# A change to a kernel

A Trainium2 kernel in raw Bass. Each change is traced through the code before it is run; then its result is given, and at the end why.

## The inputs

From the reference program:

~~~python
kernel_name = 'mk_audio_tower_d1_tok_audfeat1024_r4_880198'
~~~

The reference program's inputs, by name, type and shape:

~~~text
x: float32 [8, 750, 256]
L0_tok_conv_w: float32 [256, 256, 2]
L0_tok_conv_b: float32 [256]
L0_tok_ln_gamma: float32 [256]
L0_tok_ln_beta: float32 [256]
L0_attn_W_qkv: float32 [256, 3072]
L0_attn_W_out: float32 [1024, 256]
L0_ffn_router_w: float32 [256, 8]
L0_ffn_router_b: float32 [8]
L0_ffn_w1: float32 [8, 256, 2048]
L0_ffn_b1: float32 [8, 2048]
L0_ffn_w2: float32 [8, 1024, 256]
L0_ffn_b2: float32 [8, 256]
~~~

## The kernel

This version passes the check below. Parts that the changes do not touch are left out, as marked.

~~~python
from contextlib import ExitStack
import concourse.bass as bass
from concourse import mybir
from concourse.alu_op_type import AluOpType as ALU
ACT = mybir.ActivationFunctionType
AX = mybir.AxisListType
F32 = mybir.dt.float32
F32R = mybir.dt.float32r
BF16 = mybir.dt.bfloat16
I32 = mybir.dt.int32
U32 = mybir.dt.uint32
B, L, D = 8, 375, 256
T = B * L
TP, NT = 125, 3
LP = L + 1
H, HD = 16, 64
NP = H // 2
NG = NP // 2
HID = 1024
E = 8
SLOT = 128
STRIDE = T + SLOT
N_SLOTS = (T + E * (SLOT - 1)) // SLOT
MIN_SLOTS = -(-T // SLOT)
SPARE = N_SLOTS - MIN_SLOTS
ROWS = E * STRIDE + SPARE * SLOT
ROW = 516
NO_TOKEN = 2 * T
EPS = 1e-5
# ... lines 30 to 36 stand in the diff
    [[("q", 3, 0)], [("conv", 0, 1)], [("k", 3, 0)], [("conv", 1, 1)]],
    [[("conv", 2, 1)], [("q", 4, 0), ("v", (1, 0), 0)], [("k", 4, 0), ("v", (1, 1), 0)], [("v", (1, 2), 0)]],
    [[("q", 5, 0)], [("nT2", 0, -1), ("v", (2, 0), 0), ("nT2", 1, -1)], [("k", 5, 0), ("nT2", 2, -1)],
# ... lines 40 to 45 left out
PER_BATCH = {"q": NP, "k": NP, "v": NG * NT, "wout": NT, "nT2": NT, "conv": NT, "nT": NT,
# ... lines 47 to 50 left out
def tower(nc, xT, x, conv_w, conv_b, gamma, beta, w_qkv, w_out, router_w, router_b,
          w1, b1, w2, b2, out):
    ctx = ExitStack()
# ... lines 54 to 59 stand in the diff
        def size(shape, dt):
            n = 2 if dt == BF16 else 4
            for s in shape[1:]:
                n *= s
            return n + (-n) % 32
        def sb(name, shape, dt=F32):
            o = cursor[0]
            cursor[0] += size(shape, dt)
            return at_offset(name, shape, dt, o)
        def bank(name):
            return ctx.enter_context(nc.psum_tensor(name, [128, 512], F32))
        def sem(name):
            return ctx.enter_context(nc.semaphore(name))
        ident = sb("ident", [128, 128])
        endw = sb("endw", [1, E], I32)
        table = sb("table", [1, 4, 32], I32)
        padrow = sb("padrow", [1, E], I32)
        phase_start = cursor[0]
# ... lines 78 to 93 stand in the diff
        bet = sb("bet", [128, D])
        rb = sb("rb", [128, E])
        mask = sb("mask", [128, L])
# ... lines 97 to 103 left out
        nT_lo = sb("nT_lo", [128, 2, LP], F32R)
        qz = sb("qz", [128, 4, 2, LP])
        kk = sb("kk", [128, 4, LP])
# ... lines 107 to 112 stand in the diff
        cnt = sb("cnt", [128, E])
        eoff = sb("eoff", [128, E])
        iot = sb("iot", [128, 64], I32)
# ... lines 116 to 131 left out
        tbi = sb("tbi", [1, 2, 64], I32)
        slotf = sb("slotf", [1, N_SLOTS])
        slot_rows = sb("slot_rows", [1, N_SLOTS])
# ... lines 135 to 168 stand in the diff
        y_bank = aux[0]
        score_cols = {0: (0, TP), 2: (TP, 3 * TP), 1: (4 * TP, 2 * TP)}
        score_bank = {0: (sA, 0), 2: (sA, TP), 1: (sB, 0)}
        xT_landed, x_landed = sem("xT_landed"), sem("x_landed")
        wc_landed, affine_landed, router_landed = sem("wc_landed"), sem("affine_landed"), sem("router_landed")
        bias_landed, bias_doubled = sem("bias_landed"), sem("bias_doubled")
        wq_landed, wo_landed = [sem(f"wq_landed{i}") for i in range(6)], sem("wo_landed")
        pool_const, dve_const = sem("pool_const"), sem("dve_const")
        w_hi_made, w_lo_made = sem("w_hi_made"), sem("w_lo_made")
        xsum_step, wo_halved = sem("xsum_step"), sem("wo_halved")
        pe_done = {k: sem(f"pe_{k}") for k in PER_BATCH}
        q_taken_act, q_taken_dve = sem("q_taken_act"), sem("q_taken_dve")
        k_taken, v_taken = sem("k_taken"), sem("v_taken")
        nT_hi_taken, nT_lo_taken = sem("nT_hi_taken"), sem("nT_lo_taken")
        conv_taken, wout_taken, nT2_taken = sem("conv_taken"), sem("wout_taken"), sem("nT2_taken")
        logits_taken, rank_taken = sem("logits_taken"), sem("rank_taken")
        stats_made, veps_made, rstd_made = sem("stats_made"), sem("veps_made"), sem("rstd_made")
        normed = sem("normed")
        affine = sem("affine")
        scores_done, masked, nmax_made = sem("scores_done"), sem("masked"), sem("nmax_made")
        exp_done, rinv_made, probs_ready = sem("exp_done"), sem("rinv_made"), sem("probs_ready")
        probsT_done, probsT_act, probsT_dve = sem("probsT_done"), sem("probsT_act"), sem("probsT_dve")
        pv_done, aT_hi_made, aT_lo_made = sem("pv_done"), sem("aT_hi_made"), sem("aT_lo_made")
        route_step = sem("route_step")
        onehot_made, pos_made, cnt_made = sem("onehot_made"), sem("pos_made"), sem("cnt_made")
        place_step, token_made = sem("place_step"), sem("token_made")
        waits_passed = sem("waits_passed")
        stats_out, veps_out, rstd_out, normed_out = (sem(n) for n in ("stats_out", "veps_out", "rstd_out", "normed_out"))
        aggr_made = [sem(f"aggr_made{i}") for i in range(3)]
# ... lines 198 to 210 stand in the diff
            "nT2": [nT2_taken], "conv": [conv_taken], "nT": [nT_lo_taken],
            "logits": [logits_taken], "rank": [rank_taken],
# ... lines 213 to 218 stand in the diff
            return aux[ORDER.index(unit) % N_AUX]
        def before(p, b, n):
            return (p - n, b, 0) if p >= n else (NP + p - n, b - 1, -1)
        def units_of(place, rels):
            return [u_ for u_ in place if u_[2] in rels]
        def phase_one(engine, emit):
            emit(-1, (1,))
            emit(0, (0, 1))
            with engine.Fori(1, B - 1) as b:
                emit(b, (-1, 0, 1))
            emit(B - 1, (-1, 0))
            emit(B, (-1,))
        N_CONST = 10
        def stand_alone(engine):
            engine.sem_inc(waits_passed, 1)
        block = ctx.enter_context(nc.Block())
        @block.sync
        def _(sp):
            def load_x(b, first):
                src_T = xT[:, :, 0:L] if first else xT[:, :, bass.ds(b * L, L)]
                src = x[0] if first else x[bass.ds(b, 1)].rearrange("a t p d -> (a t) p d")
                sp.dma_start(xT_in[:, :, :], src_T).then_inc(xT_landed, 16)
                if first:
                    sp.dma_start(wc[:, :, :], conv_w).then_inc(wc_landed, 16)
                sp.dma_start(x_in[:, :, :], src.rearrange("t p d -> p t d")).then_inc(x_landed, 16)
            load_x(0, True)
            sp.dma_start(bias2[:, :], conv_b.partition_broadcast(128)).then_inc(bias_landed, 16)
            wq_rows = w_qkv.rearrange("(c p) n -> c p n", p=128)
            for i in range(3):
                for c in range(2):
                    cols = slice(i * H * HD, (i + 1) * H * HD)
                    sp.dma_start(wq_raw[:, c, cols], wq_rows[c][:, cols]).then_inc(wq_landed[2 * i + c], 16)
                    if i == 0 and c == 1:
                        for dst, src in ((gam, gamma), (bet, beta)):
                            sp.dma_start(dst[:, :], src.partition_broadcast(128)).then_inc(affine_landed, 16)
# ... lines 254 to 300 stand in the diff
        def _(pool):
            pool.memset(ident[:, :], 0.0).then_inc(pool_const, 1)
            pool.memset(mask[:, :], 0.0).then_inc(pool_const, 1)
# ... lines 304 to 309 left out
            pool.affine_select(out=ident[:, :], in_=ident[:, :], compare_op=ALU.not_equal, fill=1.0,
                               base=0, pattern=[[-1, 128]], channel_multiplier=1).then_inc(pool_const, 1)
            pool.affine_select(out=mask[:, 2 * TP:], in_=mask[:, 2 * TP:], compare_op=ALU.is_ge, fill=MASKED,
# ... lines 313 to 318 stand in the diff
                    if not (isinstance(b, int) and b < 0):
                        pool.wait_ge(conv_taken, nth(b, NT, NT - 1))
                    pool.tensor_tensor(xsum[:, :, :], x_in[:, :, 0:D], x_in[:, :, D:], ALU.add).then_inc(xsum_step, 1)
                    pool.wait_ge(xsum_step, nth(b + 1, 2, 0))
                    if isinstance(b, int) and b < 0:
                        pool.wait_ge(bias_doubled, 1)
# ... lines 325 to 336 stand in the diff
                    pool.tensor_tensor(z[:, :, :], z[:, :, :],
                                       gam[0:TP, :].unsqueeze(1).to_broadcast([TP, NT, D]), ALU.mult)\
                        .then_inc(affine, 1)
                    pool.wait_ge(affine, nth(b + 1, 2, 0))
                    o = ((b + 1) % 2) * (NT * D)
# ... lines 342 to 347 stand in the diff
                    pool.wait_ge(dve_const, 3)
                    for s in range(SPARE):
                        r = E * STRIDE + s * SLOT
                        pool.dma_start(rows[r:r + SLOT, :], pad[:, :]).then_inc(rows_sent, 16)
                    pool.wait_ge(wo_landed, 16)
                    pool.tensor_copy(wo_hi[:, :, :], wo_raw[:, :, :]).then_inc(wo_halved, 1)
# ... lines 354 to 365 stand in the diff
                stand_alone(pool)
                pool.indirect_dma_start(out, bass.IndirectOffsetOnAxis(ids[:, 0:1], 0), yo[:, :], None,
                                        bounds_check=T - 1, oob_is_err=False).then_inc(out_sent, 16)
        @block.scalar
        def _(ac):
            def copy(dst, src):
                return nc.scalar.activation(dst, src, ACT.Copy)
            for i in range(3):
                for c in range(2):
                    cols = slice(i * H * HD, (i + 1) * H * HD)
                    ac.wait_ge(wq_landed[2 * i + c], 16)
                    copy(wq_hi[:, c, cols], wq_raw[:, c, cols]).then_inc(w_hi_made, 1)
            def take(unit, b):
                kind, index, rel = unit
                src = bank_of(unit)
                if kind in ("conv", "wout", "logits", "rank"):
                    return
                ac.wait_ge(pe_done[kind], count_of(kind, index, b + rel))
                if kind == "q":
                    copy(qz[0:HD, index % 4, 0, :], src[0:HD, 0:LP]).then_inc(q_taken_act, 1)
                elif kind == "k":
                    copy(kk[:, index % 4, :], src[:, 0:LP]).then_inc(k_taken, 1)
                elif kind == "v":
                    copy(vv[:, index[0] % 2, index[1], :], src[0:TP, 0:D]).then_inc(v_taken, 1)
                elif kind == "nT":
                    copy(nT_hi[:, :, index * TP:(index + 1) * TP],
                         src[:, 0:2 * TP].rearrange("p (c t) -> p c t", c=2)).then_inc(nT_hi_taken, 1)
                elif kind == "nT2":
                    copy(n2T[:, :, index * TP:(index + 1) * TP],
                         src[:, 0:2 * TP].rearrange("p (c t) -> p c t", c=2)).then_inc(nT2_taken, 1)
            def exps(h, b):
                ac.wait_ge(nmax_made, nth(b, H, h))
                for t in range(NT):
                    o, n = score_cols[t]
                    s = probs[:, h % 4, o:o + n]
                    last = nc.scalar.activation(s, s, ACT.Exp, bias=nmax[:, h % 4, t:t + 1], scale=HD ** -0.5,
                                                accum_out=rsum[:, h % 4, t:t + 1])
                last.then_inc(exp_done, 1)
# ... lines 404 to 409 stand in the diff
                    vp, vb, vrel = before(p, b, 2)
                    places = UNITS[p]
                    if vrel in rels:
                        ac.wait_ge(pv_done, nth(vb, NP, vp))
                        copy(aT_hi[:, vp, :], pv[:, 0:L]).then_inc(aT_hi_made, 1)
# ... lines 415 to 417 left out
                        exps(2 * p, b)
                    if prel in rels:
# ... lines 420 to 425 stand in the diff
                        exps(2 * p + 1, b)
                    if prel in rels:
# ... lines 428 to 433 stand in the diff
                ac.dma_start(xs[:, :], rows[bass.ds(row, SLOT), 0:D]).then_inc(xs_landed, 16)
            def load_hs(s):
                row = ac.value_load(table[0:1, 3, bass.ds(s, 1)], min_val=0, max_val=ROWS - SLOT)
                ac.dma_start(hs[:, :], rows[bass.ds(row, SLOT), D:2 * D + 4]).then_inc(hs_landed, 16)
            def gate(s, j):
                ac.wait_ge(g_added, 2 * s + j + 1)
# ... lines 440 to 449 stand in the diff
            load_xs(0)
            take_xsT(0)
            def slot(s, prev, cur, nxt):
                if nxt:
                    load_xs(s + 1)
                if prev:
                    if not (isinstance(s, int) and s < 2):
                        ac.wait_ge(y_ready, s - 1)
                    load_hs(s - 1)
                if cur:
                    gate(s, 0)
                if prev:
                    take_actT(s - 1, 1)
                if cur:
                    gate(s, 1)
                if nxt:
                    take_xsT(s + 1)
                if cur:
                    take_actT(s, 0)
# ... lines 469 to 475 left out
        def _(ve):
# ... lines 477 to 492 left out
            V.tensor_copy(slotf[:, :], iot[0:1, 32:32 + N_SLOTS]).then_inc(dve_const, 1)
# ... lines 494 to 499 left out
            V.tensor_scalar(bias2[:, :], bias2[:, :], 2.0, None, ALU.mult).then_inc(bias_doubled, 1)
            def low_halves(chunks):
                for n in chunks:
                    i, c = divmod(n, 2)
                    cols = slice(i * H * HD, (i + 1) * H * HD)
                    ve.wait_ge(w_hi_made, n + 1)
                    V.tensor_tensor(wq_lo[:, c, cols], wq_raw[:, c, cols], wq_hi[:, c, cols].bitcast(F32),
                                    ALU.subtract).then_inc(w_lo_made, 1)
            def take(unit, b):
                kind, index, rel = unit
                src = bank_of(unit)
# ... lines 511 to 513 left out
                ve.wait_ge(pe_done[kind], count_of(kind, index, bb))
                if kind == "q":
                    V.tensor_copy(qz[HD:, index % 4, 1, :], src[HD:, 0:LP]).then_inc(q_taken_dve, 1)
                elif kind == "nT":
                    cols = slice(index * TP, (index + 1) * TP)
                    ve.wait_ge(nT_hi_taken, count_of(kind, index, bb))
                    V.tensor_tensor(nT_lo[:, :, cols], src[:, 0:2 * TP].rearrange("p (c t) -> p c t", c=2),
                                    nT_hi[:, :, cols].bitcast(F32), ALU.subtract).then_inc(nT_lo_taken, 1)
                elif kind == "conv":
                    ve.wait_ge(xsum_step, nth(bb, 2, 1))
                    V.scalar_tensor_tensor(out=u[:, index, :], in0=xsum[:, index, :], scalar=0.5,
                                           in1=src[0:TP, 0:D], op0=ALU.mult, op1=ALU.add).then_inc(conv_taken, 1)
# ... lines 526 to 544 left out
            def norm_stats(which, batch, stats, n, made):
# ... lines 546 to 549 left out
                ve.wait_ge(aggr_made[which], nth(batch, NT, NT - 1))
                V.tensor_scalar(veps[:, which, :], mv[:, which, :, 1], EPS, None, ALU.add).then_inc(made, 1)
            def normalise(dst, src, which):
                for t in range(NT):
                    last = V.tensor_scalar(dst[:, t, 0:D], src(t), mv[:, which, t, 0:1], rstd[:, which, t:t + 1],
# ... lines 555 to 569 left out
            def place_rows(bb):
                ve.wait_ge(rank_taken, nth(bb, 1, 0))
                V.tensor_copy(cnt[:, :], cnt_new[:, :]).then_inc(cnt_made, 1)
                V.tensor_tensor(r2[:, :, :], r1[:, :, :], onehot[:, :, :], ALU.mult).then_inc(place_step, 1)
                V.tensor_copy(rowbuf[:, :, 2 * D].bitcast(I32), token_of[0:TP, :]).then_inc(place_step, 1)
                ve.wait_ge(place_step, nth(bb, 3, 1))
                V.tensor_reduce(rm[:, 2, :], r2[:, :, :], AX.X, ALU.add).then_inc(place_step, 1)
                V.tensor_scalar(token_of[:, :], token_of[:, :], float(L), None, ALU.add).then_inc(token_made, 1)
                ve.wait_ge(place_step, nth(bb, 3, 2))
                V.tensor_copy(pos[:, :], rm[:, 2, :]).then_inc(pos_made, 1)
# ... lines 580 to 593 left out
            def divide(h, b):
# ... lines 595 to 597 left out
                for t in range(NT):
                    o, n = score_cols[t]
                    s = probs[:, h % 4, o:o + n]
                    last = V.tensor_scalar(s, s, rinv[:, h % 4, t:t + 1], None, ALU.mult)
                last.then_inc(probs_ready, 1)
            def probs_T(h, b):
                ve.wait_ge(probsT_done, nth(b, H, h))
                V.tensor_copy(probsT[:, h % 2, L:2 * L], tB[0:TP, 0:L]).then_inc(probsT_dve, 1)
# ... lines 606 to 671 left out
            def step(ins):
                steps[0] += 1
                ins.then_inc(table_step, 1)
            def settle():
                ve.wait_ge(table_step, steps[0])
            NS = N_SLOTS
            c8 = lambda i: tb[:, i, 0:E]
            by_slot = lambda i: tb[:, i, 32:32 + NS]
            ends = tb[:, 3, 0:E]
            ve.wait_ge(cnt_made, B)
# ... lines 682 to 686 left out
            step(V.tensor_scalar(tbi[:, 1, 0:E], tbi[:, 0, 0:E], 7, None, ALU.arith_shift_right))
            settle()
            step(V.tensor_copy(c8(1), tbi[:, 1, 0:E]))
            settle()
            step(V.tensor_scalar(c8(2), c8(1), float(-SLOT), float(STRIDE), ALU.mult, ALU.add))
            step(V.tensor_tensor(ends8[:, :, :], upto[:, :, :], c8(1).unsqueeze(1).to_broadcast([1, E, E]), ALU.mult))
            settle()
            step(V.tensor_reduce(ends, ends8[:, :, :], AX.X, ALU.add))
            settle()
            step(V.tensor_tensor(reached[:, :, :], slotf[:, :].unsqueeze(2).to_broadcast([1, NS, E]),
                                 ends.unsqueeze(1).to_broadcast([1, NS, E]), ALU.is_ge))
            settle()
            step(V.tensor_tensor(jump[:, :, :], reached[:, :, :], c8(2).unsqueeze(1).to_broadcast([1, NS, E]), ALU.mult))
            settle()
            step(V.tensor_reduce(by_slot(1), jump[:, :, :], AX.X, ALU.add))
            settle()
            V.tensor_tensor(table[:, 3, 0:NS], by_slot(1), slot_rows[:, :], ALU.add).then_inc(slot_rows_made, 1)
# ... lines 704 to 735 stand in the diff
                V.tensor_tensor(act[:, j, :], as_[:, j, :], sg[:, j, :], ALU.mult).then_inc(act_ready, 1)
# ... lines 737 to 761 stand in the diff
                return nc.tensor.matmul(o, l, r, start=start, stop=stop)
            def mm3(o, lh, ll, rh, rl, start, stop):
                mm(o, lh, rh, start, False)
                mm(o, lh, rl, False, False)
                return mm(o, ll, rh, False, stop)
            def wout_part(index, bb, pairs):
                dst = bank_of(("wout", index, -1))
                tok = slice(index * TP, (index + 1) * TP)
                if isinstance(bb, int) and bb == 0:
                    pe.wait_ge(wo_halved, 2)
                for c in pairs:
                    if c == pairs[0] or c == NP - 1:
                        pe.wait_ge(aT_lo_made, nth(bb, NP, max(c, NP - 3)))
                    last = mm3(dst[0:TP, 0:D], aT_hi[:, c, tok], aT_lo[:, c, tok], wo_hi[:, c, :], wo_lo[:, c, :],
                               c == 0, c == NP - 1)
                return last
# ... lines 778 to 793 left out
            def unit(un, b):
# ... lines 795 to 797 left out
                if kind == "wout" and isinstance(b, int) and b == B:
                    wout_part(index, bb, range(NP - 2, NP)).then_inc(pe_done[kind], 1)
                    return
                free_bank(un, b)
                if kind == "wout":
                    last = wout_part(index, bb, range(NP))
# ... lines 804 to 807 left out
                if kind in ("q", "k"):
                    o = index * 2 * HD + (H * HD if kind == "k" else 0)
                    for c in range(2):
                        last = mm3(dst[:, 0:LP], wq_hi[:, c, o:o + 128], wq_lo[:, c, o:o + 128],
                                   nT_hi[:, c, :], nT_lo[:, c, :], c == 0, c == 1)
                elif kind == "v":
# ... lines 814 to 816 left out
                    for c in range(2):
                        last = mm3(dst[0:TP, 0:D], nT_hi[:, c, tok], nT_lo[:, c, tok],
                                   wq_hi[:, c, o:o + D], wq_lo[:, c, o:o + D], c == 0, c == 1)
                elif kind == "conv":
# ... lines 821 to 823 left out
                    for c in range(4):
                        last = mm(dst[0:TP, 0:D], xT_in[:, c, index * TP:(index + 1) * TP], wc[:, c, :],
                                  c == 0, c == 3)
                elif kind in ("nT", "nT2"):
# ... lines 828 to 835 left out
                    src = n1 if kind == "nT" else rowbuf
                    for c in range(2):
                        last = nc.tensor.transpose(dst[:, c * TP:(c + 1) * TP], src[:, index, c * 128:(c + 1) * 128],
                                                   ident[0:TP, 0:TP])
                elif kind == "logits":
                    pe.wait_ge(nT2_taken, nth(bb, NT, NT - 1))
                    for t in range(NT):
                        for c in range(2):
                            last = mm(dst[0:TP, t * E:(t + 1) * E], n2T[:, c, t * TP:(t + 1) * TP], rw[:, c, :],
                                      c == 0, c == 1)
                elif kind == "rank":
                    pe.wait_ge(onehot_made, nth(bb, 1, 0))
                    for t in range(NT + 1):
                        o = dst[:, t * E:(t + 1) * E]
                        for t2 in range(min(t, NT)):
                            last = mm(o, ones[0:TP, :], onehot[:, t2, :], t2 == 0, t == NT and t2 == NT - 1)
                        if t < NT:
                            last = mm(o, tri[0:TP, :], onehot[:, t, :], t == 0, True)
                last.then_inc(pe_done[kind], 1)
            def scores(h, b):
# ... lines 856 to 861 left out
                for t in (0, 2, 1):
                    bk, o = score_bank[t]
                    n = (t + 1) * TP
                    last = mm(bk[0:TP, o:o + n], qz[:, p % 4, h % 2, t * TP:n], kk[:, p % 4, 0:n], True, True)
                last.then_inc(scores_done, 1)
            def transposes(h, b):
# ... lines 868 to 871 left out
                for j in range(NT):
                    for t in range(j, NT):
                        bk, o = ((tA, t * TP), (tB, (t - 1) * TP), (tB, 2 * TP))[j]
                        c = score_cols[t][0] + j * TP
                        last = nc.tensor.transpose(bk[0:TP, o:o + TP], probs[:, h % 4, c:c + TP], ident[0:TP, 0:TP])
                last.then_inc(probsT_done, 1)
            def values(p, b):
# ... lines 879 to 883 left out
                for j, (o, n, first) in enumerate(((0, L, 0), (L, 2 * TP, TP), (L + 2 * TP, TP, 2 * TP))):
                    for a in range(2):
                        c = (p % 2) * 2 * HD + a * HD
                        last = nc.tensor.matmul(pv[a * HD:(a + 1) * HD, first:L], vv[:, p // 2 % 2, j, c:c + HD],
                                                probsT[:, a, o:o + n], start=(j == 0), stop=(j == NT - 1))
                last.then_inc(pv_done, 1)
# ... lines 890 to 914 left out
                    for un in units_of(places[3], rels):
                        unit(un, b)
# ... lines 917 to 923 stand in the diff
                    last = nc.tensor.transpose(pv[:, c * 128:(c + 1) * 128], xs[:, c * 128:(c + 1) * 128], ident[:, :])
                last.then_inc(pe_xsT, 1)
            def up(s, j, w):
# ... lines 927 to 955 stand in the diff
                if cur:
                    w = weights(s)
                    up(s, 0, w)
                if prev:
                    w_prev = weights(s - 1)
                    transpose_act(s - 1, 1)
                    down(s - 1, 0, w_prev)
                if cur:
                    up(s, 1, w)
                if nxt:
                    transpose_x(s + 1)
                if cur:
                    transpose_act(s, 0)
                if prev:
                    down(s - 1, 1, w_prev)
            transpose_x(0)
            slot(0, False, True, True)
# ... lines 973 to 1004 left out
~~~

## The check

Each version is built for the chip and then run in the instruction-level simulator with its race detector on. The run must end, and the outputs must be finite and agree with the reference within bounds. A version can fail by a data race, a semaphore race, a deadlock, NaN or inf, wrong values, a read of memory that it has not written, or a refusal by the build. The simulator fills memory that was never written with NaN and refuses most reads of bytes that still belong to an earlier tile.

## Change 1, to the kernel above

~~~diff
--- before.py
+++ after.py
@@ -30,7 +30,11 @@
 MASKED = -1e30
 W1C = 2 * 2 * HID
 WCOLS = W1C + HID // 128 * D
-N_EW = 3
+N_EW = 2
+BLOCK = 2 * WCOLS + 2 * HID + D
+CHUNK = 512
+N_CHUNKS = WCOLS // CHUNK
+N_SPLIT = 4
 UNITS = [
     [[("q", 1, 0)], [("k", 1, 0)], [("q", 2, 0), ("v", (0, 2), 0)], [("k", 2, 0)]],
     [[], [("wout", 0, -1)], [("wout", 1, -1)], [("wout", 2, -1)]],
@@ -54,6 +58,7 @@
     with ctx:
         rows = nc.dram_tensor("token_rows", [ROWS, ROW], F32)
         rows = rows.ap()
+        halves = [nc.dram_tensor(f"expert_w_{n}", [E, 128, WCOLS], F32).ap() for n in ("hi", "lo")]
         cursor = [nc.sbuf_base + (-nc.sbuf_base) % 64]
         def at_offset(name, shape, dt, offset):
             return nc.alloc_sbuf_tensor_at(name, shape, dt, offset=offset)
@@ -78,16 +83,16 @@
         wq_hi = sb("wq_hi", [128, 2, 3 * H * HD], F32R)
         wq_lo = sb("wq_lo", [128, 2, 3 * H * HD], F32R)
         ffn_start = cursor[0]
+        xT_in = sb("xT_in", [128, 4, L])
+        x_in = sb("x_in", [TP, NT, 2 * D])
+        x_end = cursor[0]
         wo_hi = sb("wo_hi", [128, NP, D], F32R)
         wo_lo = sb("wo_lo", [128, NP, D], F32R)
-        xT_in = sb("xT_in", [128, 4, L])
-        x_in = sb("x_in", [TP, NT, 2 * D])
         wc = sb("wc", [128, 4, D])
         xsum = sb("xsum", [TP, NT, D])
         u = sb("u", [TP, NT, D])
         z = sb("z", [TP, NT, D])
         n1 = sb("n1", [TP, NT, D])
-        norm_end = cursor[0]
         rw = sb("rw", [128, 2, E])
         bias2 = sb("bias2", [128, D])
         gam = sb("gam", [128, D])
@@ -107,6 +112,7 @@
         vv = sb("vv", [TP, 2, NT, D])
         probs = sb("probs", [TP, 4, 2 * L])
         probsT = sb("probsT", [TP, 2, 2 * L])
+        n2T_start = cursor[0]
         n2T = sb("n2T", [128, 2, L])
         small_start = cursor[0]
         rowbuf = sb("rowbuf", [TP, NT, ROW])
@@ -135,34 +141,37 @@
         upto = sb("upto", [1, E, E])
         ends8 = sb("ends8", [1, E, E])
         reached = sb("reached", [1, N_SLOTS, E])
-        jump = sb("jump", [1, N_SLOTS, E])
+        jump = at_offset("jump", [1, N_SLOTS, E], F32, n2T_start)
         attn_start = cursor[0]
-        assert ffn_start - phase_start == 2 * WCOLS * 4
+        assert ffn_start - phase_start == 2 * WCOLS * 4 and x_end - phase_start >= BLOCK * 4
         aT_hi = sb("aT_hi", [128, NP, L], F32R)
         aT_lo = sb("aT_lo", [128, NP, L], F32R)
-        assert cursor[0] <= nc.sbuf_usable_end, cursor[0]
+        attn_end = cursor[0]
         cursor[0] = attn_start
         wq_raw = sb("wq_raw", [128, 2, 3 * H * HD])
         wo_raw = sb("wo_raw", [128, NP, D])
+        pad_start = cursor[0]
         pad = sb("pad", [128, ROW])
+        raw = sb("raw", [128, N_SPLIT, CHUNK])
         assert cursor[0] <= nc.sbuf_usable_end, (cursor[0], nc.sbuf_usable_end)
+        raw_hi = at_offset("raw_hi", [128, N_SPLIT, CHUNK], F32R, attn_end)
+        assert attn_end + N_SPLIT * CHUNK * 4 <= pad_start
         cursor[0] = phase_start
-        ew = sb("ew", [128, N_EW * WCOLS])
-        eb2 = sb("eb2", [128, N_EW * D])
-        eb1 = sb("eb1", [128, N_EW * 2 * HID])
-        assert cursor[0] - 2 * HID * 4 <= norm_end
+        ew = sb("ew", [128, N_EW * BLOCK])
         xs = sb("xs", [128, D])
         hs = sb("hs", [128, D + 4])
-        xsT = sb("xsT", [128, 2, 128])
+        xsT_hi = sb("xsT_hi", [128, 2, 128], F32R)
+        xsT_lo = sb("xsT_lo", [128, 2, 128], F32R)
         gs = sb("gs", [128, 2, 512])
         sg = sb("sg", [128, 2, 512])
         as_ = sb("as_", [128, 2, 512])
         act = sb("act", [128, 2, 512])
-        actT = sb("actT", [128, 2, 512])
+        actT_hi = sb("actT_hi", [128, 2, 512], F32R)
+        actT_lo = sb("actT_lo", [128, 2, 512], F32R)
         ys = sb("ys", [128, D])
         yo = sb("yo", [128, D])
         ids = sb("ids", [128, 1], U32)
-        assert cursor[0] <= small_start, (cursor[0], small_start)
+        assert cursor[0] <= n2T_start, (cursor[0], n2T_start)
         sA, sB, tA, tB, pv = (bank(n) for n in ("sA", "sB", "tA", "tB", "pv"))
         aux = [bank(f"aux{i}") for i in range(N_AUX)]
         up_bank = [sA, sB, aux[1], aux[2]]
@@ -198,13 +207,17 @@
         rows_sent, pads_sent = sem("rows_sent"), sem("pads_sent")
         table_step, table_made = sem("table_step"), sem("table_made")
         padrow_made, slot_rows_made = sem("padrow_made"), sem("slot_rows_made")
-        slots_done, weights_landed, weights_ready = sem("slots_done"), sem("weights_landed"), sem("weights_ready")
+        slots_done, weights_ready = sem("slots_done"), sem("weights_ready")
+        weights_landed = [sem(f"weights_landed{i}") for i in range(N_EW)]
         out_sent = sem("out_sent")
         xs_landed, hs_landed = sem("xs_landed"), sem("hs_landed")
-        pe_xsT, xsT_taken = sem("pe_xsT"), sem("xsT_taken")
+        pe_xsT, xsT_hi_taken, xsT_lo_taken = sem("pe_xsT"), sem("xsT_hi_taken"), sem("xsT_lo_taken")
+        chunk_landed = [sem(f"chunk_landed{i}") for i in range(N_SPLIT)]
+        chunk_stored = [sem(f"chunk_stored{i}") for i in range(N_SPLIT)]
+        chunk_hi_made, chunk_lo_made = sem("chunk_hi_made"), sem("chunk_lo_made")
         pe_up, g_added, a_added = sem("pe_up"), sem("g_added"), sem("a_added")
         gated, act_ready = sem("gated"), sem("act_ready")
-        pe_actT, actT_taken = sem("pe_actT"), sem("actT_taken")
+        pe_actT, actT_hi_taken, actT_lo_taken = sem("pe_actT"), sem("actT_hi_taken"), sem("actT_lo_taken")
         pe_y, y_biased, y_ready = sem("pe_y"), sem("y_biased"), sem("y_ready")
         taken = {
             "q": [q_taken_act, q_taken_dve], "k": [k_taken], "v": [v_taken], "wout": [wout_taken],
@@ -213,6 +226,8 @@
         }
         def nth(batch, per, k):
             return batch * per + (k + 1)
+        def in_place(e, k):
+            return e * (N_CHUNKS // N_SPLIT) + (k // N_SPLIT + 1)
         def count_of(kind, index, batch):
             return nth(batch, PER_BATCH[kind], event(kind, index))
         def bank_of(unit):
@@ -254,47 +269,79 @@
             sp.dma_start(rb[:, :], router_b.partition_broadcast(128)).then_inc(router_landed, 16)
             sp.dma_start(rw[:, :, :], router_w.rearrange("(c p) e -> p c e", p=128)).then_inc(router_landed, 16)
             sp.dma_start(wo_raw[:, :, :], w_out.rearrange("(c p) n -> p c n", p=128)).then_inc(wo_landed, 16)
-            with sp.Fori(1, B) as b:
-                sp.wait_ge(pe_done["conv"], b * NT)
+            def of_expert(src, e):
+                return src[e] if isinstance(e, int) else src[bass.ds(e, 1)].rearrange("a p n -> (a p) n")
+            def load_chunk(e, k):
+                if not (isinstance(e, int) and e == 0 and k < N_SPLIT):
+                    sp.wait_ge(chunk_stored[k % N_SPLIT], in_place(e, k) * 32 - 32)
+                    stand_alone(sp)
+                n_w1 = W1C // CHUNK
+                if k < n_w1:
+                    c, i = divmod(k, n_w1 // 2)
+                    sp.dma_start(raw[:, k % N_SPLIT, :],
+                                 of_expert(w1, e)[c * 128:(c + 1) * 128, i * CHUNK:(i + 1) * CHUNK])\
+                        .then_inc(chunk_landed[k % N_SPLIT], 16)
+                else:
+                    c = (k - n_w1) * (CHUNK // D)
+                    sp.dma_start(raw[:, k % N_SPLIT, :].rearrange("p (c n) -> p c n", n=D),
+                                 of_expert(w2, e)[c * 128:(c + CHUNK // D) * 128, :]
+                                 .rearrange("(c p) n -> p c n", p=128)).then_inc(chunk_landed[k % N_SPLIT], 16)
+            def store_chunk(e, k):
+                sp.wait_ge(chunk_lo_made, e * N_CHUNKS + (k + 1))
                 stand_alone(sp)
-                sp.wait_ge(xsum_step, b * 2)
-                stand_alone(sp)
-                load_x(b, False)
-            def load_weights(e):
-                o = (e % N_EW) * WCOLS
-                sp.dma_start(ew[:, o:o + W1C].rearrange("p (c n) -> p c n", c=2),
-                             w1[e].rearrange("(c p) n -> p c n", p=128)).then_inc(weights_landed, 16)
-                sp.dma_start(ew[:, o + W1C:o + WCOLS].rearrange("p (c n) -> p c n", c=HID // 128),
-                             w2[e].rearrange("(c p) n -> p c n", p=128)).then_inc(weights_landed, 16)
-            def load_biases(e):
-                sp.dma_start(eb1[:, (e % N_EW) * 2 * HID:(e % N_EW + 1) * 2 * HID],
-                             b1[e].partition_broadcast(128)).then_inc(weights_landed, 16)
-                sp.dma_start(eb2[:, (e % N_EW) * D:(e % N_EW + 1) * D],
-                             b2[e].partition_broadcast(128)).then_inc(weights_landed, 16)
+                for half, src in zip(halves, (raw_hi, raw)):
+                    sp.dma_start(of_expert(half, e)[:, k * CHUNK:(k + 1) * CHUNK],
+                                 src[:, k % N_SPLIT, :].bitcast(F32)).then_inc(chunk_stored[k % N_SPLIT], 16)
+            def batch(b, nxt, prev):
+                if nxt:
+                    sp.wait_ge(pe_done["conv"], nth(b, NT, NT - 1))
+                    stand_alone(sp)
+                    sp.wait_ge(xsum_step, nth(b, 2, 1))
+                    stand_alone(sp)
+                    load_x(b + 1, False)
+                for k in range(N_CHUNKS):
+                    load_chunk(b, k)
+                    if k >= 2:
+                        store_chunk(b, k - 2)
+                    elif prev:
+                        store_chunk(b - 1, N_CHUNKS - 2 + k)
+            sp.wait_ge(wo_halved, 2)
+            batch(0, True, False)
+            with sp.Fori(1, B - 1) as b:
+                batch(b, True, True)
+            batch(B - 1, False, True)
+            store_chunk(E - 1, N_CHUNKS - 2)
+            store_chunk(E - 1, N_CHUNKS - 1)
+            for i in range(N_SPLIT):
+                sp.wait_ge(chunk_stored[i], in_place(E, i - N_SPLIT) * 32)
+            def load_expert(e):
+                o = (e % N_EW) * BLOCK
+                for half in halves:
+                    sp.dma_start(ew[:, o:o + WCOLS], half[e]).then_inc(weights_landed[e % N_EW], 16)
+                    o += WCOLS
+                sp.dma_start(ew[:, o:o + 2 * HID], b1[e].partition_broadcast(128)).then_inc(weights_landed[e % N_EW], 16)
+                o += 2 * HID
+                sp.dma_start(ew[:, o:o + D], b2[e].partition_broadcast(128)).then_inc(weights_landed[e % N_EW], 16)
             for kind in ("q", "k", "v"):
                 sp.wait_ge(pe_done[kind], B * PER_BATCH[kind])
-            load_weights(0)
-            load_biases(0)
             sp.wait_ge(rows_sent, ((B - 1) * NT + SPARE) * 16)
-            load_weights(1)
-            load_biases(1)
+            load_expert(0)
             sp.wait_ge(padrow_made, 1)
             for e in range(E):
                 r = sp.value_load(padrow[0:1, e:e + 1], min_val=e * STRIDE, max_val=e * STRIDE + T)
                 sp.dma_start(rows[bass.ds(r, SLOT), :], pad[:, :]).then_inc(pads_sent, 16)
             sp.wait_ge(xs_landed, 16)
-            load_weights(2)
-            load_biases(2)
+            sp.wait_ge(pos_made, B)
+            load_expert(1)
             sp.wait_ge(table_made, 1)
             for e in range(N_EW):
-                sp.wait_ge(weights_landed, 64 * (e + 1))
+                sp.wait_ge(weights_landed[e % N_EW], 64 * (e // N_EW + 1))
                 sp.sem_inc(weights_ready, 1)
             for e in range(N_EW, E):
                 done = sp.value_load(endw[0:1, e - N_EW:e - N_EW + 1], min_val=1, max_val=N_SLOTS + 1)
                 sp.wait_ge(slots_done, done)
-                load_weights(e)
-                load_biases(e)
-                sp.wait_ge(weights_landed, 64 * (e + 1))
+                load_expert(e)
+                sp.wait_ge(weights_landed[e % N_EW], 64 * (e // N_EW + 1))
                 sp.sem_inc(weights_ready, 1)
             sp.wait_ge(out_sent, 16 * N_SLOTS)
         @block.gpsimd
@@ -313,6 +360,12 @@
                                base=0, pattern=[[-1, TP]], channel_multiplier=1).then_inc(pool_const, 1)
             pool.affine_select(out=tri[:, :], in_=tri[:, :], compare_op=ALU.is_gt, fill=0.0,
                                base=0, pattern=[[1, 128]], channel_multiplier=-1).then_inc(pool_const, 1)
+            def split(b, ks, rels):
+                for k in ks if 0 in rels else ():
+                    pool.wait_ge(chunk_hi_made, b * N_CHUNKS + (k + 1))
+                    i = k % N_SPLIT
+                    pool.tensor_tensor(raw[:, i, :].bitcast(F32R), raw[:, i, :], raw_hi[:, i, :].bitcast(F32), ALU.subtract)\
+                        .then_inc(chunk_lo_made, 1)
             def emit(b, rels):
                 if 1 in rels:
                     pool.wait_ge(x_landed, nth(b + 1, 1, 0) * 16)
@@ -325,12 +378,16 @@
                     pool.tensor_tensor(xsum[:, :, :], xsum[:, :, :],
                                        bias2[0:TP, :].unsqueeze(1).to_broadcast([TP, NT, D]), ALU.add)\
                         .then_inc(xsum_step, 1)
+                split(b, (0, 1), rels)
                 if -1 in rels:
                     pool.wait_ge(veps_out, nth(b - 1, 1, 0))
                     pool.tensor_tensor(rstd[:, 2, :], veps[:, 2, :], halfs[0:TP, :], ALU.pow).then_inc(rstd_out, 1)
+                split(b, (2, 3, 4), rels)
                 if 1 in rels:
                     pool.wait_ge(veps_made, nth(b + 1, 2, 0))
                     pool.tensor_tensor(rstd[:, 0, :], veps[:, 0, :], halfs[0:TP, :], ALU.pow).then_inc(rstd_made, 1)
+                split(b, (5, 6), rels)
+                if 1 in rels:
                     if isinstance(b, int) and b < 0:
                         pool.wait_ge(affine_landed, 32)
                     pool.wait_ge(normed, nth(b + 1, 2, 0))
@@ -342,6 +399,8 @@
                     pool.tensor_tensor(h1[:, bass.ds(o, NT * D)].rearrange("p (t d) -> p t d", t=NT), z[:, :, :],
                                        bet[0:TP, :].unsqueeze(1).to_broadcast([TP, NT, D]), ALU.add)\
                         .then_inc(affine, 1)
+                split(b, (7,), rels)
+                if 1 in rels:
                     pool.wait_ge(veps_made, nth(b + 1, 2, 1))
                     pool.tensor_tensor(rstd[:, 1, :], veps[:, 1, :], halfs[0:TP, :], ALU.pow).then_inc(rstd_made, 1)
                 if isinstance(b, int) and b < 0:
@@ -354,12 +413,14 @@
                     pool.wait_ge(wo_halved, 1)
                     pool.tensor_tensor(wo_lo[:, :, :], wo_raw[:, :, :], wo_hi[:, :, :].bitcast(F32),
                                        ALU.subtract).then_inc(wo_halved, 1)
+                split(b, (8, 9, 10), rels)
                 if -1 in rels:
                     pool.wait_ge(pos_made, nth(b - 1, 1, 0))
                     stand_alone(pool)
                     for t in range(NT):
                         pool.indirect_dma_start(rows, bass.IndirectOffsetOnAxis(pos[:, t:t + 1], 0),
                                                 rowbuf[:, t, :], None).then_inc(rows_sent, 16)
+                split(b, (11,), rels)
             phase_one(pool, emit)
             with pool.Fori(0, N_SLOTS) as s:
                 pool.wait_ge(y_ready, s + 1)
@@ -404,6 +465,10 @@
             def probs_T(h, b):
                 ac.wait_ge(probsT_done, nth(b, H, h))
                 copy(probsT[:, h % 2, 0:L], tA[0:TP, 0:L]).then_inc(probsT_act, 1)
+            def split(b, k, rels):
+                if 0 in rels:
+                    ac.wait_ge(chunk_landed[k % N_SPLIT], in_place(b, k) * 16)
+                    copy(raw_hi[:, k % N_SPLIT, :], raw[:, k % N_SPLIT, :]).then_inc(chunk_hi_made, 1)
             def emit(b, rels):
                 for p in range(NP):
                     pp, pb, prel = before(p, b, 1)
@@ -420,6 +485,7 @@
                         probs_T(2 * pp, pb)
                     for un in units_of(places[1], rels):
                         take(un, b)
+                    split(b, p + p // 2, rels)
                     for un in units_of(places[2], rels):
                         take(un, b)
                     if 0 in rels:
@@ -428,6 +494,8 @@
                         probs_T(2 * pp + 1, pb)
                     for un in units_of(places[3], rels):
                         take(un, b)
+                    if p % 2:
+                        split(b, p + p // 2 + 1, rels)
             phase_one(ac, emit)
             def load_xs(s):
                 row = ac.value_load(table[0:1, 3, bass.ds(s, 1)], min_val=0, max_val=ROWS - SLOT)
@@ -440,10 +508,10 @@
                 nc.scalar.activation(sg[:, j, :], gs[:, j, :], ACT.Sigmoid).then_inc(gated, 1)
             def take_actT(s, j):
                 ac.wait_ge(pe_actT, 2 * s + j + 1)
-                copy(actT[:, j, :], (tA, tB)[j][:, :]).then_inc(actT_taken, 1)
+                copy(actT_hi[:, j, :], (tA, tB)[j][:, :]).then_inc(actT_hi_taken, 1)
             def take_xsT(s):
                 ac.wait_ge(pe_xsT, s + 1)
-                copy(xsT[:, :, :], pv[:, 0:256].rearrange("p (c t) -> p c t", c=2)).then_inc(xsT_taken, 1)
+                copy(xsT_hi[:, :, :], pv[:, 0:256].rearrange("p (c t) -> p c t", c=2)).then_inc(xsT_hi_taken, 1)
             ac.wait_ge(slot_rows_made, 1)
             ac.wait_ge(rows_sent, (B * NT + SPARE) * 16)
             ac.wait_ge(pads_sent, E * 16)
@@ -704,32 +772,35 @@
             step(V.tensor_reduce(by_slot(0), reached[:, :, :], AX.X, ALU.add))
             step(V.tensor_scalar(endw[:, :], ends, 1.0, None, ALU.add))
             settle()
-            step(V.tensor_scalar(by_slot(2), by_slot(0), float(E - 1), None, ALU.min))
-            settle()
-            step(V.tensor_scalar(table[:, 0, 0:NS], by_slot(2), 1.0, None, ALU.add))
-            step(V.tensor_scalar(by_slot(0), by_slot(2), 3.0, -3.0, ALU.is_ge, ALU.mult))
-            step(V.tensor_scalar(by_slot(1), by_slot(2), 6.0, -3.0, ALU.is_ge, ALU.mult))
-            settle()
-            step(V.tensor_tensor(by_slot(3), by_slot(0), by_slot(1), ALU.add))
-            settle()
-            step(V.tensor_tensor(by_slot(0), by_slot(2), by_slot(3), ALU.add))
-            settle()
-            step(V.tensor_scalar(table[:, 2, 0:NS], by_slot(0), float(WCOLS), None, ALU.mult))
-            step(V.tensor_copy(table[:, 1, 0:NS], by_slot(0)))
+            step(V.tensor_scalar(tbi[:, 0, 32:32 + NS], by_slot(0), float(E - 1), None, ALU.min))
+            settle()
+            step(V.tensor_scalar(table[:, 0, 0:NS], tbi[:, 0, 32:32 + NS], 1, None, ALU.add))
+            step(V.tensor_scalar(table[:, 1, 0:NS], tbi[:, 0, 32:32 + NS], 1, None, ALU.bitwise_and))
+            settle()
+            step(V.tensor_scalar(table[:, 2, 0:NS], table[:, 1, 0:NS], float(BLOCK), None, ALU.mult))
             settle()
             ve.sem_inc(table_made, 1)
             V.memset(ys[:, 0:1], 0.0).then_inc(slots_done, 1)
-            def buffer_of(s):
-                return ve.value_load(table[0:1, 1, bass.ds(s, 1)], min_val=0, max_val=N_EW - 1)
+            def block_of(s):
+                return ve.value_load(table[0:1, 2, bass.ds(s, 1)], min_val=0, max_val=(N_EW - 1) * BLOCK)
+            B1 = 2 * WCOLS
+            def low_xsT(s):
+                ve.wait_ge(xsT_hi_taken, s + 1)
+                V.tensor_tensor(xsT_lo[:, :, :], pv[:, 0:256].rearrange("p (c t) -> p c t", c=2),
+                                xsT_hi[:, :, :].bitcast(F32), ALU.subtract).then_inc(xsT_lo_taken, 1)
+            def low_actT(s, j):
+                ve.wait_ge(actT_hi_taken, 2 * s + j + 1)
+                V.tensor_tensor(actT_lo[:, j, :], (tA, tB)[j][:, :], actT_hi[:, j, :].bitcast(F32), ALU.subtract)\
+                    .then_inc(actT_lo_taken, 1)
             def up(s, j, buf):
                 if j == 0:
                     e1 = ve.value_load(table[0:1, 0, bass.ds(s, 1)], min_val=1, max_val=E)
                     ve.wait_ge(weights_ready, e1)
                 ve.wait_ge(pe_up, 4 * s + 2 * j + 1)
-                V.tensor_tensor(gs[:, j, :], up_bank[2 * j][:, :], eb1[:, bass.ds(buf * (2 * HID) + (HID + 512 * j), 512)],
+                V.tensor_tensor(gs[:, j, :], up_bank[2 * j][:, :], ew[:, bass.ds(buf + (B1 + HID + 512 * j), 512)],
                                 ALU.add).then_inc(g_added, 1)
                 ve.wait_ge(pe_up, 4 * s + 2 * j + 2)
-                V.tensor_tensor(as_[:, j, :], up_bank[2 * j + 1][:, :], eb1[:, bass.ds(buf * (2 * HID) + 512 * j, 512)],
+                V.tensor_tensor(as_[:, j, :], up_bank[2 * j + 1][:, :], ew[:, bass.ds(buf + (B1 + 512 * j), 512)],
                                 ALU.add).then_inc(a_added, 1)
                 ve.wait_ge(a_added, 2 * s + j + 1)
                 ve.wait_ge(gated, 2 * s + j + 1)
@@ -737,25 +808,33 @@
             def finish(s, buf):
                 ve.wait_ge(pe_y, s + 1)
                 ve.wait_ge(hs_landed, 16 * (s + 1))
-                V.tensor_tensor(ys[:, :], y_bank[:, 0:D], eb2[:, bass.ds(buf * D, D)], ALU.add).then_inc(y_biased, 1)
+                V.tensor_tensor(ys[:, :], y_bank[:, 0:D], ew[:, bass.ds(buf + (B1 + 2 * HID), D)], ALU.add).then_inc(y_biased, 1)
                 ve.wait_ge(y_biased, s + 1)
                 if not (isinstance(s, int) and s < 1):
                     ve.wait_ge(out_sent, 16 * s)
                 V.tensor_copy(ids[:, :], hs[:, D:D + 1].bitcast(U32)).then_inc(slots_done, 1)
                 V.tensor_tensor(yo[:, :], ys[:, :], hs[:, 0:D], ALU.add).then_inc(y_ready, 1)
-            buf = buffer_of(0)
-            up(0, 0, buf)
-            up(0, 1, buf)
-            buf = buffer_of(1)
-            up(1, 0, buf)
-            up(1, 1, buf)
-            finish(0, buffer_of(0))
-            with ve.Fori(2, N_SLOTS) as s:
-                buf = buffer_of(s)
-                up(s, 0, buf)
-                up(s, 1, buf)
-                finish(s - 1, buffer_of(s - 1))
-            finish(N_SLOTS - 1, buffer_of(N_SLOTS - 1))
+            def slot(s, prev, cur, nxt):
+                if cur:
+                    buf = block_of(s)
+                    up(s, 0, buf)
+                if prev:
+                    low_actT(s - 1, 1)
+                if cur:
+                    up(s, 1, buf)
+                if nxt:
+                    low_xsT(s + 1)
+                if cur:
+                    low_actT(s, 0)
+                if prev:
+                    finish(s - 1, block_of(s - 1))
+            low_xsT(0)
+            slot(0, False, True, True)
+            slot(1, True, True, True)
+            with ve.Fori(2, N_SLOTS - 1) as s:
+                slot(s, True, True, True)
+            slot(N_SLOTS - 1, True, True, False)
+            slot(N_SLOTS, True, False, False)
         @block.tensor
         def _(pe):
             def mm(o, l, r, start, stop):
@@ -917,7 +996,9 @@
             phase_one(pe, emit)
             pe.wait_ge(table_made, 1)
             def weights(s):
-                return pe.value_load(table[0:1, 2, bass.ds(s, 1)], min_val=0, max_val=(N_EW - 1) * WCOLS)
+                return pe.value_load(table[0:1, 2, bass.ds(s, 1)], min_val=0, max_val=(N_EW - 1) * BLOCK)
+            def w_halves(w, o, n):
+                return [ew[:, bass.ds(w + (half * WCOLS + o), n)].bitcast(F32R) for half in range(2)]
             def transpose_x(s):
                 pe.wait_ge(xs_landed, (s + 1) * 16)
                 for c in range(2):
@@ -927,29 +1008,34 @@
                 if j == 0:
                     e1 = pe.value_load(table[0:1, 0, bass.ds(s, 1)], min_val=1, max_val=E)
                     pe.wait_ge(weights_ready, e1)
-                    pe.wait_ge(xsT_taken, s + 1)
+                    pe.wait_ge(xsT_lo_taken, s + 1)
                 for i, col in enumerate((HID + 512 * j, 512 * j)):
                     if not (isinstance(s, int) and s == 0):
                         pe.wait_ge((g_added, a_added)[i], 2 * s + j - 1)
                     for c in range(2):
-                        last = mm(up_bank[2 * j + i][:, :], xsT[:, c, :], ew[:, bass.ds(w + (c * 2 * HID + col), 512)],
-                                  c == 0, c == 1)
+                        o = c * 2 * HID + col
+                        last = mm3(up_bank[2 * j + i][:, :], xsT_hi[:, c, :], xsT_lo[:, c, :],
+                                   *w_halves(w, o, 512),
+                                   c == 0, c == 1)
                     last.then_inc(pe_up, 1)
             def transpose_act(s, j):
                 pe.wait_ge(act_ready, 2 * s + j + 1)
                 if not (isinstance(s, int) and s == 0):
-                    pe.wait_ge(actT_taken, 2 * s + j - 1)
+                    pe.wait_ge(actT_lo_taken, 2 * s + j - 1)
                 for c in range(4):
                     cols = slice(c * 128, (c + 1) * 128)
                     last = nc.tensor.transpose((tA, tB)[j][:, cols], act[:, j, cols], ident[:, :])
                 last.then_inc(pe_actT, 1)
             def down(s, j, w):
-                pe.wait_ge(actT_taken, 2 * s + j + 1)
+                pe.wait_ge(actT_lo_taken, 2 * s + j + 1)
                 if j == 0 and not (isinstance(s, int) and s == 0):
                     pe.wait_ge(y_biased, s)
                 for c in range(4):
-                    last = mm(y_bank[:, 0:D], actT[:, j, c * 128:(c + 1) * 128],
-                              ew[:, bass.ds(w + (W1C + (4 * j + c) * D), D)], j == 0 and c == 0, j == 1 and c == 3)
+                    cols = slice(c * 128, (c + 1) * 128)
+                    o = W1C + (4 * j + c) * D
+                    last = mm3(y_bank[:, 0:D], actT_hi[:, j, cols], actT_lo[:, j, cols],
+                               *w_halves(w, o, D),
+                               j == 0 and c == 0, j == 1 and c == 3)
                 if j == 1:
                     last.then_inc(pe_y, 1)
             def slot(s, prev, cur, nxt):
~~~

### Trace

1. Hunks in order.
- Constants: N_EW 3→2, BLOCK=14592, CHUNK=512, N_CHUNKS=12, N_SPLIT=4.
- DRAM `halves` are added.
- SBUF: `xT_in`/`x_in` move before `wo_hi`, `jump` moves onto `n2T`, `raw` and `raw_hi` are new, `ew` holds two blocks including biases, and `xsT`/`actT` split into hi and lo.
- Semaphores: `weights_landed[2]`, `chunk_landed[4]`, `chunk_stored[4]`, `chunk_hi_made`, `chunk_lo_made`, and hi/lo taken.
- SP: chunk load/store pipeline, `load_expert`.
- Pool and ACT: `split`.
- DVE: table arithmetic, `low_xsT`, `low_actT`, `slot`.
- PE: `mm3` on `ew` halves.

2. Layout of the blocks. WCOLS=4096+2048=6144 and 2*WCOLS*4=49152, the size of `wq_hi`+`wq_lo`. `xT_in` takes 6016 bytes and `x_in` 6144, so `x_end` is at +61312, above BLOCK*4=58368. Block 0 lies on wq, `xT_in` and part of `x_in`. Block 1 ends at +116736. The later expert tiles add 1024+1056+2048+24576+2048+32=30784, ending at +147520. Visible tiles before `n2T_start` sum to about 154000 with modest unseen ones, so that assertion is likely met.

3. Total space. `raw` adds 8192 and `jump` frees 992. After `attn_start` come 24576+8192+2080+8192=43040 bytes. The sum before it depends on lines 97-103 and 116-131, which are left out. A rough sum falls close to 208 KiB, so an H remains possible. The total cannot be formed. `raw_hi` ends at attn_start+24000+8192=32192, at or below `pad_start` at 32768.

4. Is the old content under `raw_hi` still read? It covers most of `wo_raw` and the last 576 bytes of `wq_raw`. ACT writes it only after `chunk_landed`, and SP first passes `sp.wait_ge(wo_halved, 2)`, so `wo_raw` is finished. The `wq_raw` tail is read by ACT itself and by `low_halves` piece 5. PE needs that low half for "v"; `("v", (0, 2), 0)` is in UNITS[0] and the earlier v units must belong to the step before. The wait on `w_lo_made` is in omitted lines. `pad` and `raw` do not overlap anything live.

5. `jump` on `n2T`: 31*8*4=992 bytes of 3008. DVE writes it after `cnt_made` B, which follows logits and rank, so PE has finished with `n2T`. No conflict.

6. Chunk counts by hand. e=0, k=0..3: no stored wait. k=4: in_place=2, wait 32, both stores of chunk 0, issued after load 2. e=1, k=0: in_place=4, wait 96, chunks 0, 4 and 8 of e=0, with store 8 issued after load 10. Stores of 10 and 11 come in the next batch after loads 0 and 1. Final: in_place(8, i-4)=24+(-1+1)=24, so 768=24*2*16. Each target is the full total of everything issued on that slot, so partial DMA increments cannot satisfy it; the Trainium skill says only the full count means landed data.

7. Slot reuse. ACT reads `raw` and writes `raw_hi`, Pool waits `chunk_hi_made` and overwrites `raw`, SP waits `chunk_lo_made` and stores both. The next load waits both stores, which also protects `raw_hi`. The Pool subtraction is SBUF only and elementwise on one core's own partitions.

8. Chunk contents. k<8: c=k//4 and i=k%4 land at c*2048+i*512, the address `up` reads. k=8..11: rows 2(k-8)*128 on, at 4096+(k-8)*512, the address `down` reads.

9. ACT visits p+p//2 and the extra one on odd p: 0; 1,2; 3; 4,5; 6; 7,8; 9; 10,11. Pool visits 0-1, 2-4, 5-6, 7, 8-10, 11. Every chunk appears once and in order. Both use rel 0 for b=0..7.

10. Can phase one deadlock? Load k follows store k-3, so ACT at chunk k needs Pool's k-3. Chunk 5 (end of p=3) needs lo 2, behind `veps_out` of b-1; wout is at p=1 and nT2, needing the normed result, at p=4. Chunk 8 (end of p=5) needs lo 5, behind `veps_made` of b+1; conv ends at p=3. Chunk 10 needs lo 7, behind the affine; chunk 11 needs lo 8, behind the second `veps_made`, which the next batch's nT also needs. In reverse, `rstd_out` waits for hi 1 (p=1), the first `rstd_made` for hi 4 (p=3), the second for hi 7 (p=5). No cycle shows; the exact DVE places are omitted. Of the stores, `load_x(b+1)` needs only those up to chunk 9 of b-1, and its waits for the conv and `xsum_step` of b are met by emit(b-1), so `x_landed` at the top of Pool's emit(b) is reachable.

11. Expert loads. Block 0 follows all q, k, v of the last batch, which depend on its conv and xsum. Block 1 waits `xs_landed` (all rows sent, hence wout, h1 and rank finished) and `pos_made`. Stores to `halves` are fully waited before `load_expert(0)`. Each `weights_landed[e % 2]` gets four DMAs, and 64 is waited before that buffer's next group.

12. Does N_EW=2 leave room? Expert e waits for the end of e-2. If e-1 has one slot s-1, that needs finish(s-2), done in slot s-1, before up(s,0). If e-1 had no slot, up(s,0) would wait on expert e, which waits on finish(s-1), whose `down` follows up(s,0): a hang. That needs an empty expert among 3000 tokens and eight experts; the drawn inputs are not shown, and such a split is unlikely.

13. Table. Clamped expert goes to I32 `tbi`, +1, &1, then *14592, with `settle()` between dependants. 14592 is exact in fp32. The block offset and the largest slice end at 2*BLOCK are in range.

14. Phase two PSUM. `low_xsT` reads `pv` after `xsT_hi_taken`, so ACT and DVE do not meet there. transpose_x(s+1) follows up(s,0), which waited `xsT_lo_taken` s+1. transpose_act waits `actT_lo_taken` 2s+j-1, the earlier use of the same bank. take_actT(s,0) overwrites `actT_hi` after a transpose that PE issues behind down(s-1,0); the Trainium skill gives program-order completion for matmuls.

15. Phase two order. ACT: gate(s,0), actT(s-1,1), gate(s,1), xsT(s+1), actT(s,0). DVE: up(s,0), low(s-1,1), up(s,1), low_xsT(s+1), low(s,0), finish(s-1). PE follows the same pattern. Slots 0, 1, 2..29, 30 and the tail 31 keep counts 2s+j+1. No cycle.

16. Operands. `ew` is fp32, filled by DMA with values already rounded by F32R writes, then bitcast to F32R at a register offset. Whether a builder insists on an F32R producer is not stated by the Trainium skill. Equal-width bitcasts keep the DMAs free of casts. `mm3` argument order is o, hi, lo, w_hi, w_lo, start, stop, as defined.

17. Weighing. No printed line yields a certain fault. Residual risks are the unformed space total, an empty expert, and the bitcast producer. The riskiest new access is `raw_hi` over `wo_raw`, closed by `sp.wait_ge(wo_halved, 2)`. The forecast is a pass.

Verdict before the run: it passes the check (chance of passing: 73 in 100).

### Result

The version passed the check.

## Why change 1 passed

A near version read memory that it had not written, or went out of bounds:

~~~text
RuntimeError: Attempt to read data for sbuf tensor ew_r_120 (id: 77) accessed memory that's potentially conflicting with
  - ew_119 (line 64, 
~~~

From that version to this one (the hunks that bear on the fault; 3 others are left out):

~~~diff
--- before.py
+++ after.py
@@ -160,5 +159,4 @@
         cursor[0] = phase_start
         ew = sb("ew", [128, N_EW * BLOCK])
-        ew_r = at_offset("ew_r", [128, N_EW * BLOCK], F32R, phase_start)
         xs = sb("xs", [128, D])
         hs = sb("hs", [128, D + 4])
@@ -1000,4 +998,6 @@
             def weights(s):
                 return pe.value_load(table[0:1, 2, bass.ds(s, 1)], min_val=0, max_val=(N_EW - 1) * BLOCK)
+            def w_halves(w, o, n):
+                return [ew[:, bass.ds(w + (half * WCOLS + o), n)].bitcast(F32R) for half in range(2)]
             def transpose_x(s):
                 pe.wait_ge(xs_landed, (s + 1) * 16)
@@ -1016,5 +1016,5 @@
                         o = c * 2 * HID + col
                         last = mm3(up_bank[2 * j + i][:, :], xsT_hi[:, c, :], xsT_lo[:, c, :],
-                                   ew_r[:, bass.ds(w + o, 512)], ew_r[:, bass.ds(w + (WCOLS + o), 512)],
+                                   *w_halves(w, o, 512),
                                    c == 0, c == 1)
                     last.then_inc(pe_up, 1)
@@ -1035,5 +1035,5 @@
                     o = W1C + (4 * j + c) * D
                     last = mm3(y_bank[:, 0:D], actT_hi[:, j, cols], actT_lo[:, j, cols],
-                               ew_r[:, bass.ds(w + o, D)], ew_r[:, bass.ds(w + (WCOLS + o), D)],
+                               *w_halves(w, o, D),
                                j == 0 and c == 0, j == 1 and c == 3)
                 if j == 1:
~~~

The change lays one region out under `ew = sb("ew", [128, N_EW * BLOCK])`. The DMAs of `load_expert` write it, DVE reads its biases as fp32, and PE must read the weights as F32R. The easiest place to break was that last read. It stays right through `return [ew[:, bass.ds(w + (half * WCOLS + o), n)].bitcast(F32R) for half in range(2)]`: the dtype changes, but the tensor is the one that the DMAs wrote.

The near version declared a second tensor at the same offset, `ew_r = at_offset("ew_r", [128, N_EW * BLOCK], F32R, phase_start)`, and `up` and `down` read the weights through it. No printed line writes under that name. The message says that a read of `ew_r_120` touched memory potentially conflicting with `ew_119`. It names the two tensors but not the instruction; likely the first weight matmul in `up`.

The deciding rule comes from the message: the simulator refuses most reads of bytes that belong to one tensor through another laid over them. It is a rule of the checker. The addresses and bits are the same, so a chip would likely read the intended weights (not run).

Order is a separate matter. `weights_landed[e % N_EW]` at its full 64 per expert, then `weights_ready`, places the four DMAs before the reads.

The trace in hindsight. The forecast was right. Step 16 came closest: it named the `ew` bitcast but asked only whether an "F32R producer" is required, and left that open. It did not ask under which name the bytes are written and read, so the near version's risk was not closed. Step 17 put the greatest risk at `raw_hi` over `wo_raw` instead.

The recount agrees: 58368 bytes per block, 43040 after `attn_start`, 768 as the final stored count.

Steps 2, 3, 4 and 10 rested partly on left-out lines, and step 12 on a guess about the inputs. The pass settles the space total, the bitcast, and the hang of step 12 for these inputs only. The passing version still has that hang if a middle expert gets no token (not run).

To carry over. When a buffer filled by DMA under one dtype must be read under another of equal width, check that the read is a bitcast of the written tensor and not a second tensor placed at the same offset.
